# Pre-LayerNorm rotary grouped-query attention plus top-two LoRA expert feed-forward

A Trainium2 kernel in raw Bass, and a series of changes to it. Each change is traced through the code, then its result is given.

Each of the five queues (`sp`, `pool`, `act`, `dve`, `pe`) runs its own stream: a prologue, `step(0, first=True)`, and `step(b)` inside a `Fori` loop, which is `Fori(1, B - 1)` on all but `sp`; a last step and the rest of the last block's work follow in lines left out. A step covers `G` = 4 head groups of `NPOS` = 11 positions, written (g, p) here; it runs attention for block b (group number n = 4b + g), prepares block b + 1, and calls `ffn_task(b - 1, g, p)` for the feed-forward of the block before. In PSUM, `max_ps` and `sc_ps` are used in alternating halves, `a_ps` is shared by the jobs that `a_jobs` lists in order, and the two banks of `f_ps` are shared by the uses in `F_PREP` and `F_FFN`. Counting semaphores alone order the queues: `a_previous` and `f_previous` give the reader that must finish before a shared region is written again, and `a_full` and `f_full` tell readers that it is filled.

## The inputs

The reference program's inputs, by name, type and shape:

~~~text
L0_attn_x: float32 [4, 512, 128]
L0_attn_Wqa: float32 [128, 64]
L0_attn_Wqb: float32 [64, 128]
L0_attn_Wkva: float32 [128, 32]
L0_attn_Wkvb: float32 [32, 64]
L0_attn_Wout: float32 [128, 128]
L0_attn_bout: float32 [128]
L0_ffn_wi: float32 [512, 128]
L0_ffn_bi: float32 [512]
L0_ffn_wo: float32 [128, 512]
L0_ffn_bo: float32 [128]
L0_ffn_lora_A: float32 [8, 16, 128]
L0_ffn_lora_B: float32 [8, 512, 16]
L0_ffn_gate_w: float32 [8, 128]
L0_ffn_gate_b: float32 [8]
~~~

## The kernel

This version passes the check below. Parts that the changes do not touch are left out, as marked.

~~~python
from contextlib import ExitStack
import concourse.bass as bass
from concourse import mybir
ALU = mybir.AluOpType
ACT = mybir.ActivationFunctionType
AX = mybir.AxisListType
F32 = mybir.dt.float32
BF16 = mybir.dt.bfloat16
P = 128
LN_EPS = 1e-5
MASKED = -1e30
SLOTS = 8
MAX_ROW = 48
NPOS = 11
MAX_UNITS = 11
EXP_UNITS = 10
MAX_LEAD = 6
BASE_AT = [(1, 8), (1, 9), (2, 9), (2, 10)]
FIRST_AT = [(2, 4), (2, 5), (2, 9), (2, 10)]
RELU_AT = [(2, 5), (2, 6), (2, 10), (3, 0)]
SECOND_AT = [(2, 7), (2, 7), (3, 0), (3, 1)]
HIDDEN_AT = [(2, 8), (2, 9), (3, 1), (3, 2)]
DOWN_AT = [(3, 3), (3, 4), (3, 5), (3, 6)]
SETUP_IDENT = 3
SETUP = 9
def max_at(n, g, p):
    if p < MAX_UNITS - MAX_LEAD:
        return n + 1, (g + 1) % 4, p + MAX_LEAD
    return n + 2, (g + 2) % 4, p - (MAX_UNITS - MAX_LEAD)
def max_place(k):
    if k == 0:
        return 0, 0, 4, P
    if k < 3:
        return 1, 2 * (k - 1), 2, 2 * P
    if k < 7:
# ... lines 36 to 43 left out
def bass_preln_attention_moe_lora(nc: bass.Bass, x, w_q, w_kv, w_big, rows, tables, y):
    B, _, T, E = x.shape
    S = T * P
    D = 8
    H = E // D
    G = 4
    HG = H // G
    HK = H + G
    QL = w_q.shape[0]
    KVL = w_kv.shape[0]
    NE = 8
    R = P // NE
    FC = 4
    QKV = (HK + G) * D
    SCALE = float(D) ** -0.5
    assert S == 512 and E == P and HG == 4 and T == 4
    with ExitStack() as ctx:
        def sb(name, shape, dt=F32):
            return ctx.enter_context(nc.sbuf_tensor(name, shape, dt))
        def sem(name):
            return ctx.enter_context(nc.semaphore(name))
# ... lines 65 to 149 left out
        max_ps = ctx.enter_context(nc.psum_tensor("max_ps", [P, 2, S], F32))
        sc_ps = ctx.enter_context(nc.psum_tensor("sc_ps", [P, 2, S], F32))
        pv_ps = ctx.enter_context(nc.psum_tensor("pv_ps", [P, S], F32))
        a_ps = ctx.enter_context(nc.psum_tensor("a_ps", [P, S], F32))
        f_ps = ctx.enter_context(nc.psum_tensor("f_ps", [P, 2, S], F32))
# ... lines 155 to 221 left out
        HEAD_START = [(stats2, 1), (hid_done, FC), (ffn_done, 1), (y_done, 1), (y_out, 16)]
        block = ctx.enter_context(nc.Block())
        def a_jobs(first, last):
            jobs = []
            for g in range(G):
                if not (last and g >= 2):
                    jobs += [("q_t", g), ("k_t", g)]
                if g == 2 and not first:
                    jobs += [("u1_t", 0), ("ud_t", 0)]
                if g > 0 and not (last and g == 3):
                    jobs.append(("max_t", g))
                if not (first and g == 0):
                    jobs.append(("out_t", g))
                if g == 0:
                    jobs.append(("max_t", g))
            return jobs
        PRO_JOBS = [("q_t", 0), ("k_t", 0), ("q_t", 1), ("k_t", 1), ("max_t", 0)]
        LAST_JOBS = [("out_t", 0), ("u1_t", 0), ("ud_t", 0)]
        def a_index(b, name, g=0):
            if isinstance(b, int) and b < 0:
                return PRO_JOBS.index((name, g))
            if isinstance(b, int) and b == B:
                return a_index(B - 1, "out_t", 3) + 1 + LAST_JOBS.index((name, g))
            first, last = isinstance(b, int) and b == 0, isinstance(b, int) and b == B - 1
            k = a_jobs(first, last).index((name, g))
            if first:
                return len(PRO_JOBS) + k
            return (b - 1) * len(a_jobs(False, False)) + (len(PRO_JOBS) + len(a_jobs(True, False)) + k)
        def a_previous(b, name, g=0):
# ... lines 251 to 254 left out
                return a_reader(*PRO_JOBS[k - 1])
            if isinstance(b, int) and b == B:
                k = LAST_JOBS.index((name, g))
                return [a_reader("out_t", 4 * B - 2), a_reader("out_t", 4 * B - 1), (ut_done, 2 * B - 1)][k]
            jobs = a_jobs(isinstance(b, int) and b == 0, isinstance(b, int) and b == B - 1)
            k = jobs.index((name, g))
            if k == 0:
                return a_reader("out_t", 4 * b - 2) if not isinstance(b, int) or b else a_reader("max_t", 0)
            before, at = jobs[k - 1]
            if before in ("u1_t", "ud_t"):
                return ut_done, 2 * b - 1 if before == "u1_t" else 2 * b
            return a_reader(before, 4 * b + at + {"q_t": 2, "k_t": 2, "out_t": -1, "max_t": 1}[before])
        def a_reader(name, group):
            return {"q_t": qt_done, "k_t": kt_done, "out_t": att_done, "max_t": maxt_done}[name], group + 1
        F_PREP = [["xn1_t", "qkv1"], ["qkv0"]]
        F_FFN = [["x1", "xn2_t", "logit", "c0", "c0+", "c2", "c2+"],
                 ["att_t", "u", "c1", "c1+", "c3", "c3+", "ffn"]]
        def f_bank(name):
            return 0 if name in F_PREP[0] + F_FFN[0] else 1
        def f_use(b, name):
            bank = f_bank(name)
            if name in F_PREP[bank]:
                ffns = 0 if isinstance(b, int) and b < 2 else b - 2
                preps, k = b, F_PREP[bank].index(name)
            else:
                ffns, k = b, F_FFN[bank].index(name)
                preps = min(b + 3, B) if isinstance(b, int) else b + 3
            return bank, len(F_FFN[bank]) * ffns + (len(F_PREP[bank]) * preps + k)
        def f_previous(b, name):
            bank = f_bank(name)
            if name in F_PREP[bank]:
                k = F_PREP[bank].index(name)
# ... lines 287 to 290 left out
                if isinstance(b, int) and b == 1:
                    return [f_reader(0, F_PREP[bank][-1])]
                return [f_reader(b - 1, F_PREP[bank][-1]), f_reader(b - 3, F_FFN[bank][-1])]
            k = F_FFN[bank].index(name)
            if k > 0:
                return [f_reader(b, F_FFN[bank][k - 1])]
            if isinstance(b, int) and b + 2 >= B:
                return [f_reader(b - 1, F_FFN[bank][-1])]
            return [f_reader(b + 2, F_PREP[bank][-1])]
        def f_reader(b, name):
            if name[0] == "c":
                if name[-1] == "+":
                    return hid_done, FC * (b + 1) + int(name[1]) + 1
                return relu_done, FC * b + int(name[1]) + 1
            return {"xn1_t": (xn1t_done, b + 1), "qkv0": (raw_done, 2 * b + 1), "qkv1": (raw_done, 2 * b + 2),
                    "att_t": (att_t_done, b + 1), "x1": (x1_done, b + 1), "xn2_t": (xn2t_done, b + 1),
                    "u": (u_copied, b + 1), "logit": (logit_read, b + 1), "ffn": (ffn_done, b + 2)}[name]
        def wait_from(eng, semaphore, value):
            if not (isinstance(value, int) and value <= 0):
                eng.wait_ge(semaphore, value)
        def wait_apart(eng, semaphore, value):
            eng.wait_ge(semaphore, value)
            if not isinstance(value, int):
                eng.sem_inc(passed, 1)
        def rotation(t0, t1):
            both = raw[:, t0:t1, 0:HK * D].rearrange("p t (h d) -> p t h d", d=D)
            a, b, cos, sin = (v[:, t0:t1] for v in (rot_a, rot_b, cos_t, sin_t))
            n, h = t1 - t0, D // 2
            return [(a, both, cos.to_broadcast([P, n, HK, D])),
                    (b[:, :, :, 0:h], both[:, :, :, h:D], sin[:, :, :, 0:h].to_broadcast([P, n, HK, h])),
                    (b[:, :, :, h:D], both[:, :, :, 0:h], sin[:, :, :, h:D].to_broadcast([P, n, HK, h]))]
        def rotation_sums(t0, t1):
            return [(rq[:, t0 * H:t1 * H, :].rearrange("p (t h) d -> p t h d", h=H),
                     rot_a[:, t0:t1, 0:H, :], rot_b[:, t0:t1, 0:H, :]),
                    (rk[:, t0 * G:t1 * G, :].rearrange("p (t h) d -> p t h d", h=G),
                     rot_a[:, t0:t1, H:HK, :], rot_b[:, t0:t1, H:HK, :])]
        @block.sync
        def _(sp):
# ... lines 329 to 334 left out
            def load_x(b):
                wait_from(sp, xn1_done, b)
                sp.dma_start(x_sb[:, :, :], x[b]).then_inc(x_in, 16)
            def load_residual(b):
                wait_from(sp, bias_added, b)
                sp.dma_start(x_res[:, :, :], x[b]).then_inc(xres_in, 16)
            def max_rows(n, g):
                sp.wait_ge(maxt_done, n + 1)
                for c in range(2):
                    r = 64 * c + MAX_ROW
                    sp.dma_start(q_t[r:r + 3, g, :, :], max_t[3 * c:3 * c + 3, :, :]).then_inc(max_rows_in, 16)
            def store(b):
                sp.wait_ge(y_done, b + 2)
                sp.dma_start(y[b], y_sb[:, :, :]).then_inc(y_out, 16)
            def step(b, first=False, last=False, load=True):
                for g in range(G):
                    if g == 1:
                        load_residual(b)
                        if load:
                            load_x(b + 2)
                    if not (last and g == 3):
                        max_rows(4 * b + g + 1, (g + 1) % G)
                    if g == 3 and not first:
                        store(b - 1)
            load_x(1)
# ... lines 360 to 368 left out
        def _(pool):
# ... lines 370 to 372 left out
            def done(ins):
                nonlocal n_setup
                ins.then_inc(setup, 1)
                n_setup += 1
# ... lines 377 to 393 left out
            def rstd(stats, n, var, ve, out, chain, k, ready):
                wait_apart(pool, stats, n)
                nc.gpsimd.tensor_scalar(ve[:, :], var[:, :, 1], LN_EPS, None, ALU.add).then_inc(chain, 1)
                pool.wait_ge(chain, k)
                nc.gpsimd.tensor_tensor(out[:, :], ve[:, :], neg_half[:, :], ALU.pow).then_inc(ready, 1)
            def rstd1_of(b):
                rstd(stats1, b + 1, mv1, ve1, rstd1, c_pool, 2 * b if not isinstance(b, int) or b else 1, rstd1_done)
            def rotate_products(b):
                pool.wait_ge(raw_done, 2 * b + 2)
                for out, in0, in1 in rotation(0, T):
                    last = nc.gpsimd.tensor_tensor(out, in0, in1, ALU.mult)
                last.then_inc(c_pool, 1)
# ... lines 406 to 418 left out
            def values(b, g0, g1):
                wait_from(pool, pv_full, 4 * b + g1 - 4)
                wait_apart(pool, raw_done, 2 * b + 2)
                v = raw[:, :, HK * D:QKV].rearrange("p t (g d) -> p t g d", d=D)
                nc.gpsimd.tensor_copy(v_aug[:, :, g0:g1, 0:D], v[:, :, g0:g1, :]).then_inc(v_done, 1)
            def clear_later_keys(n, g, k):
                pr = probs[:, g % 2]
                units = [(4, 0, 4, 0), (8, 4, 8, 0), (8, 4, 8, 384), (10, 8, 10, None)]
                after, u0, u1_, col = units[k]
                wait_apart(pool, exp_done, EXP_UNITS * n + after)
                if col is None:
                    v = pr[:, u0:u1_, :].rearrange("p u (i q) -> p (u i) q", i=2)[:, :, 0:P]
# ... lines 431 to 441 left out
            def rstd2_of(b):
                rstd(stats2, b + 2, mv2, ve2, rstd2, c_pool2, b + 1, rstd2_done)
            def step(b, first=False, last=False):
                for g in range(G):
                    n = 4 * b + g
                    if g == 0 and not last:
                        rstd1_of(b + 1)
                    if g == 1 and not first:
                        rstd2_of(b - 1)
                    if g == 1 and not last:
                        rotate_sums(b + 1)
                    clear_later_keys(n, g, 0)
                    if g == 0 and not first:
                        values(b, 3, 4)
                        add_out_bias(b - 1)
                    if g == 1 and not last:
                        split_rests(b + 1)
                    clear_later_keys(n, g, 1)
                    clear_later_keys(n, g, 2)
                    if g == 0 and not last:
                        rotate_products(b + 1)
                    clear_later_keys(n, g, 3)
                    if g == 3 and not last:
                        values(b + 1, 0, 3)
# ... lines 466 to 469 left out
            values(0, 3, 4)
            step(0, first=True)
            with pool.Fori(1, B - 1) as b:
                step(b)
# ... lines 474 to 477 left out
        def _(act):
            def a_read(b, name, g=0):
                act.wait_ge(a_full, a_index(b, name, g) + 1)
            def raw_copy(b, j):
                bank, k = f_use(b, f"qkv{j}")
                act.wait_ge(f_full[bank], k + 1)
                if j == 0:
                    wait_from(act, rope_done, b)
                    wait_from(act, v_done, 2 * b)
                nc.scalar.activation(raw[:, 2 * j:2 * j + 2, :],
                                     f_ps[:, bank, 0:2 * QKV].rearrange("p (t c) -> p t c", t=2), ACT.Copy)\
                  .then_inc(raw_done, 1)
            def k_t_copy(n, step, slot, g):
                a_read(step, "k_t", slot)
                wait_from(act, sc_full, EXP_UNITS * (n - 3))
                nc.scalar.activation(k_t[0:64, g, 0, :], a_bf[0:64, 0:S], ACT.Copy)
                nc.scalar.activation(k_t[64:P, g, 1, :], a_bf[64:P, 0:S], ACT.Copy).then_inc(kt_done, 1)
            def max_t_copy(n, step, slot):
                a_read(step, "max_t", slot)
                wait_from(act, max_rows_in, 32 * n)
                nc.scalar.activation(max_t[:, :, :], a_bf[0:6, :].rearrange("p (a q) -> p a q", a=2), ACT.Copy)\
                  .then_inc(maxt_done, 1)
            def exp_unit(n, g, k):
                if k == 0:
                    wait_from(act, pv_full, n - 1)
                act.wait_ge(sc_full, EXP_UNITS * n + k + 1)
                nc.scalar.activation(probs[:, g % 2, k, :], sc_ps[:, k % 2, :], ACT.Exp, scale=SCALE)\
                  .then_inc(exp_done, 1)
            def o_copy(n):
                act.wait_ge(pv_full, n + 1)
                wait_from(act, att_done, n)
                nc.scalar.activation(o_sb[:, :], pv_ps[:, :], ACT.Copy).then_inc(o_copied, 1)
            def f_copy(b, name, out, ready):
                bank, k = f_use(b, name)
                act.wait_ge(f_full[bank], k + 1)
                nc.scalar.activation(out[:, :], f_ps[:, bank, :], ACT.Copy).then_inc(ready, 1)
            def a_copy(b, name, out):
                a_read(b + 1, name)
                nc.scalar.activation(out[:, :], a_ps[:, :], ACT.Copy).then_inc(ut_done, 1)
            def router_exp(b):
                act.wait_ge(logit_done, b + 1)
                nc.scalar.activation(ex[:, :, :], logit[:, :, :], ACT.Exp).then_inc(ex_done, 1)
            def relu(b, c):
                bank, k = f_use(b, f"c{c}")
                act.wait_ge(f_full[bank], k + 1)
                act.wait_ge(hid_done, FC * (b + 1))
                nc.scalar.activation(relu1[:, c, :], f_ps[:, bank, :], ACT.Relu, bias=bi[:, c:c + 1])\
                  .then_inc(relu_done, 1)
            def ffn_task(b, g, p):
                if (g, p) == (1, 4):
                    f_copy(b, "xn2_t", xn2_t, xn2t_done)
                if (g, p) == (1, 7):
                    router_exp(b)
                if (g, p) == (1, 6):
                    f_copy(b, "u", u, u_copied)
                if (g, p) == (2, 3):
                    a_copy(b, "u1_t", u1_t)
                if (g, p) == (2, 5):
                    a_copy(b, "ud_t", ud_t)
                if (g, p) in RELU_AT:
                    relu(b, RELU_AT.index((g, p)))
            def step(b, first=False, last=False):
                for g in range(G):
                    n = 4 * b + g
                    for p in range(NPOS):
                        if p == (7 if g or first else 8) and not (last and g == 3):
                            max_t_copy(n + 1, b, g)
                        if p == 2 and not (last and g >= 2):
                            k_t_copy(n + 2, b, g, (g + 2) % G)
                        if p < EXP_UNITS:
                            exp_unit(n, g, p)
                        if g == 0 and p == 5 and not last:
                            f_copy(b + 1, "xn1_t", xn1_t, xn1t_done)
                        if p == 4 and not (first and g == 0):
                            o_copy(n - 1)
                        if g == 0 and not last:
                            if p == 7:
                                raw_copy(b + 1, 0)
                            if p == 8:
                                raw_copy(b + 1, 1)
                        if not first:
                            ffn_task(b - 1, g, p)
            act.wait_ge(wqkv_ps, 1)
            nc.scalar.activation(wqkv[:, :], max_ps[:, 0, 0:QKV], ACT.Copy).then_inc(wqkv_done, 1)
            f_copy(0, "xn1_t", xn1_t, xn1t_done)
            raw_copy(0, 0)
            raw_copy(0, 1)
# ... lines 565 to 568 left out
            act.wait_ge(big_in, 32)
            step(0, first=True)
            with act.Fori(1, B - 1) as b:
                step(b)
# ... lines 573 to 578 left out
        def _(dve):
# ... lines 580 to 587 left out
            def normalise(xs, mv, rs, out, tiles, ready):
# ... lines 589 to 591 left out
                if t == T - 1:
                    last.then_inc(ready, 1)
            def stats1_of(b):
                dve.wait_ge(x_in, 16 * (b + 1))
                norm_stats(x_sb, st1, mv1, c_prep, b + 1, stats1)
            def normalise1(b, half):
                dve.wait_ge(rstd1_done, b + 1)
                wait_from(dve, xn1t_done, b)
                normalise(x_sb, mv1, rstd1, xn1, range(2 * half, 2 * half + 2), xn1_done)
# ... lines 601 to 611 left out
            def high_q(b):
                dve.wait_ge(rope_done, b + 1)
                wait_from(dve, qt_done, 4 * b)
                nc.vector.tensor_copy(q_slots[:, :, 0:3, :], rq[:, :, :].rearrange("p r (o d) -> p r o d", o=1)
                                      .to_broadcast([P, T * H, 3, D])).then_inc(high_done, 1)
# ... lines 617 to 622 left out
            def rests_first():
                dve.wait_ge(high_done, 1)
                nc.vector.tensor_tensor(rest_q[:, :, :], rq[:, :, :], q_slots[:, :, 0, :], ALU.subtract).then_inc(rest_done, 1)
                dve.wait_ge(high_done, 2)
                nc.vector.tensor_tensor(rest_k[:, :, :], rk[:, :, :], k_slots[:, :, 0, 2, :], ALU.subtract).then_inc(rest_done, 1)
            def mid_q(b):
                dve.wait_ge(rest_done, 2 * b + 1)
                nc.vector.tensor_copy(q_slots[:, :, 3:6:2, :], rest_q[:, :, :].rearrange("p r (o d) -> p r o d", o=1)
                                      .to_broadcast([P, T * H, 2, D])).then_inc(mid_done, 1)
# ... lines 632 to 637 left out
            def low_q(b):
                dve.wait_ge(mid_done, 2 * b + 1)
                nc.vector.tensor_tensor(q_slots[:, :, 4, :], rest_q[:, :, :], q_slots[:, :, 3, :], ALU.subtract)\
                  .then_inc(parts_done, 1)
# ... lines 642 to 646 left out
            def q_t_copy(n, step, slot, g):
                dve.wait_ge(a_full, a_index(step, "q_t", slot) + 1)
                wait_from(dve, sc_full, EXP_UNITS * (n - 3))
                nc.vector.tensor_copy(q_t[:, g, :, :].rearrange("p a q -> p (a q)"), a_bf[:, :])\
                  .then_inc(qt_done, 1)
            def max_unit(n, g, k):
                t, h0, nh, width = max_place(k)
                dve.wait_ge(max_full, MAX_UNITS * n + k + 1)
                if k == 0:
                    wait_from(dve, max_parts_done, n)
                src = max_ps[:, (g + k) % 2, 0:nh * width].rearrange("p (h k) -> p h k", h=nh)
                nc.vector.tensor_reduce(neg_max[:, t, h0:h0 + nh], src, AX.X, ALU.max, negate=True)\
                  .then_inc(max_done, 1)
            def split_max(n):
                dve.wait_ge(max_done, MAX_UNITS * (n + 1))
                wait_from(dve, maxt_done, n)
                nc.vector.tensor_copy(max_parts[:, :, :, 0], neg_max[:, :, :]).then_inc(c_max, 1)
                dve.wait_ge(c_max, 3 * n + 1)
                nc.vector.tensor_tensor(max_rest[:, :, :], neg_max[:, :, :], max_parts[:, :, :, 0], ALU.subtract)\
                  .then_inc(c_max, 1)
                dve.wait_ge(c_max, 3 * n + 2)
                nc.vector.tensor_copy(max_parts[:, :, :, 1], max_rest[:, :, :]).then_inc(c_max, 1)
                dve.wait_ge(c_max, 3 * n + 3)
                nc.vector.tensor_tensor(max_parts[:, :, :, 2], max_rest[:, :, :], max_parts[:, :, :, 1], ALU.subtract)\
                  .then_inc(max_parts_done, 1)
            def normalise_att(n, b, step, slot, g):
                dve.wait_ge(a_full, a_index(step, "out_t", slot) + 1)
                v = a_ps[:, :].rearrange("p (t h d) -> p t h d", t=T, h=HG)
                nc.vector.reciprocal(rcp[:, :, :], v[:, :, :, D]).then_inc(c_att, 1)
                dve.wait_ge(c_att, n + 1)
                if g == 0:
                    wait_from(dve, att_t_done, b)
                nc.vector.tensor_tensor(att[:, :, HG * g:HG * g + HG, :], v[:, :, :, 0:D],
                                        rcp[:, :, :].rearrange("p t (h o) -> p t h o", o=1)
                                        .to_broadcast([P, T, HG, D]), ALU.mult).then_inc(att_done, 1)
            def att_t_copy(b):
                bank, k = f_use(b, "att_t")
                dve.wait_ge(f_full[bank], k + 1)
                nc.vector.tensor_copy(att_t[:, :], f_ps[:, bank, :]).then_inc(att_t_done, 1)
            def residual(b):
                bank, k = f_use(b, "x1")
                dve.wait_ge(f_full[bank], k + 1)
                dve.wait_ge(bias_added, b + 1)
                dve.wait_ge(y_done, b + 1)
                nc.vector.tensor_tensor(x1[:, :, :], f_ps[:, bank, :].rearrange("p (t d) -> p t d", t=T),
                                        x_bias[:, :, :], ALU.add).then_inc(x1_done, 1)
            def stats2_of(b):
                dve.wait_ge(x1_done, b + 1)
                norm_stats(x1, st2, mv2, c_ffn, (ROUTER_CHAIN + 1) * b + 1, stats2)
            def normalise2(b, half):
                dve.wait_ge(rstd2_done, b + 1)
                normalise(x1, mv2, rstd2, xn2, range(2 * half, 2 * half + 2), xn2_done)
            def over(a):
                return a[:, :].rearrange("p (t o) -> p t o", o=1).to_broadcast([P, T, NE])
            ROUTER_CHAIN = 13
            def linked(b, i):
                dve.wait_ge(c_ffn, (ROUTER_CHAIN + 1) * b + (i + 1))
            def link(ins):
                ins.then_inc(c_ffn, 1)
            rank = rank_row.rearrange("p (o e) -> p o e", o=1).to_broadcast([P, T, NE])
            def router_logits(b):
                bank, k = f_use(b, "logit")
                dve.wait_ge(f_full[bank], k + 1)
                nc.vector.tensor_tensor(logit[:, :, :], f_ps[:, bank, 0:T * NE].rearrange("p (t e) -> p t e", t=T),
                                        gate_b_row.rearrange("p (o e) -> p o e", o=1).to_broadcast([P, T, NE]),
                                        ALU.add).then_inc(logit_read, 1)
                dve.wait_ge(logit_read, b + 1)
                link(nc.vector.tensor_reduce(lmax[:, :], logit[:, :, :], AX.X, ALU.max))
                linked(b, 1)
                nc.vector.tensor_tensor(logit[:, :, :], logit[:, :, :], over(lmax), ALU.subtract)\
                  .then_inc(logit_done, 1)
            def router_best(b):
# ... lines 719 to 728 left out
            def router_first(b):
                linked(b, 5)
                link(nc.vector.tensor_tensor(hot1[:, :, :], tie[:, :, :], over(tmax), ALU.is_equal))
                nc.vector.reciprocal(ersum[:, :], esum[:, :])
            def router_others(b):
                linked(b, 6)
                link(nc.vector.scalar_tensor_tensor(out=ex[:, :, :], in0=hot1[:, :, :], scalar=-2.0,
                                                    in1=ex[:, :, :], op0=ALU.mult, op1=ALU.add))
                linked(b, 7)
                link(nc.vector.tensor_reduce(top2[:, :], ex[:, :, :], AX.X, ALU.max))
            def router_next(b):
                linked(b, 8)
                link(nc.vector.tensor_tensor(tie[:, :, :], ex[:, :, :], over(top2), ALU.is_equal))
                link(nc.vector.tensor_tensor(tsum[:, :], top1[:, :], top2[:, :], ALU.add))
            def router_second(b):
                linked(b, 12)
                link(nc.vector.tensor_tensor(hot2[:, :, :], tie[:, :, :], over(tmax), ALU.is_equal))
                nc.vector.tensor_tensor(gate[:, :], tsum[:, :], ersum[:, :], ALU.mult)
                linked(b, 13)
                nc.vector.tensor_tensor(hot_d[:, :, :], hot2[:, :, :], hot1[:, :, :], ALU.subtract).then_inc(hot_done, 1)
            def low_rank(b, expert):
                dve.wait_ge(u_copied, b + 1)
                if expert == 0:
                    linked(b, 6)
                else:
                    dve.wait_ge(hot_done, b + 1)
                out, hot = ((u1, hot1), (ud, hot_d))[expert]
                nc.vector.tensor_tensor(out[:, :, :, :], u[:, :].rearrange("p (t e r) -> p t e r", t=T, e=NE),
                                        hot[:, :, :].rearrange("p t (e o) -> p t e o", o=1)
                                        .to_broadcast([P, T, NE, R]), ALU.mult).then_inc(u_done, 1)
            def hidden(b, c):
                bank, k = f_use(b, f"c{c}+")
                dve.wait_ge(f_full[bank], k + 1)
                nc.vector.scalar_tensor_tensor(out=hid[:, c, :], in0=f_ps[:, bank, :], scalar=neg_bi[:, c:c + 1],
                                               in1=relu1[:, c, :], op0=ALU.max, op1=ALU.add).then_inc(hid_done, 1)
            def add_out_const(b):
                bank, k = f_use(b, "ffn")
                dve.wait_ge(f_full[bank], k + 1)
                nc.vector.tensor_tensor(ffn[:, :, :], f_ps[:, bank, :].rearrange("p (t d) -> p t d", t=T),
                                        out_const[:, :].rearrange("p (o d) -> p o d", o=1).to_broadcast([P, T, E]),
                                        ALU.add).then_inc(ffn_done, 1)
            def output(b):
                dve.wait_ge(ffn_done, b + 2)
                dve.wait_ge(y_out, 16 * (b + 1))
                for t in range(T):
                    last = nc.vector.scalar_tensor_tensor(out=y_sb[:, t, :], in0=ffn[:, t, :], scalar=gate[:, t:t + 1],
                                                          in1=x1[:, t, :], op0=ALU.mult, op1=ALU.add)
                last.then_inc(y_done, 1)
            def ffn_task(b, g, p):
                if (g, p) == (0, 8):
                    att_t_copy(b)
                if (g, p) == (0, 10):
                    residual(b)
                if (g, p) == (1, 0):
                    stats2_of(b)
                if (g, p) == (1, 2):
                    normalise2(b, 0)
                if (g, p) == (1, 3):
                    normalise2(b, 1)
                if (g, p) in ROUTER_AT:
                    task, *args = ROUTER_AT[g, p]
                    task(b, *args)
                if (g, p) in HIDDEN_AT:
                    hidden(b, HIDDEN_AT.index((g, p)))
                if (g, p) == (3, 8):
                    add_out_const(b)
                if (g, p) == (3, 9):
                    output(b)
            def step(b, first=False, last=False):
                for g in range(G):
                    n = 4 * b + g
                    for p in range(NPOS):
                        if p == 5 and not (last and g == 3):
                            split_max(n + 1)
                        if (g, p) == (0, 0) and not last:
                            stats1_of(b + 1)
                        m, place, k = max_at(n, g, p)
                        if not (last and (g == 3 or g == 2 and k < MAX_LEAD)):
                            max_unit(m, place, k)
                        if p == 0 and not (last and g >= 2):
                            q_t_copy(n + 2, b, g, (g + 2) % G)
                        if p == (9 if g else 5) and not (first and g == 0):
                            normalise_att(n - 1, b if g else b - 1, b, g, (g - 1) % G)
                        if not last and (g, p) in PREP_AT:
                            task, *args = PREP_AT[g, p]
                            task(b + 1, *args)
                        if not first:
                            ffn_task(b - 1, g, p)
            ROUTER_AT = {(1, 7): [router_logits], (1, 8): [router_best], (1, 9): [router_ties, 3], (1, 10): [router_first],
                         (2, 0): [low_rank, 0], (2, 1): [router_others], (2, 2): [router_next],
                         (2, 3): [router_ties, 10], (2, 4): [router_second], (2, 5): [low_rank, 1]}
            PREP_AT = {(0, 2): [normalise1, 0], (0, 3): [normalise1, 1], (1, 4): [high_q], (1, 6): [high_k],
                       (1, 7): [mid_q], (1, 8): [mid_k], (1, 9): [low_q], (1, 10): [low_k]}
            stats1_of(0)
            nc.vector.memset(q_parts[:, :, MAX_ROW:], 0.0)
            nc.vector.memset(k_parts[:, :, :, MAX_ROW:MAX_ROW + 3], 1.0)
            nc.vector.memset(k_parts[:, :, :, MAX_ROW + 3:], 0.0)
# ... lines 826 to 847 left out
            for k in range(MAX_LEAD):
                max_unit(1, 1, k)
            step(0, first=True)
            with dve.Fori(1, B - 1) as b:
                step(b)
# ... lines 853 to 858 left out
        def _(pe):
            def a_write(step, name, g=0):
                wait_from(pe, *a_previous(step, name, g))
            def f_write(b, name):
                for semaphore, value in f_previous(b, name):
                    pe.wait_ge(semaphore, value)
                return f_bank(name)
            def project(b, j):
                bank = f_write(b, f"qkv{j}")
                pe.wait_ge(xn1t_done, b + 1)
                for i in range(2):
                    t = 2 * j + i
                    last = nc.tensor.matmul(f_ps[:, bank, i * QKV:(i + 1) * QKV], xn1_t[:, t * P:(t + 1) * P], wqkv[:, :],
                                            start=True, stop=True)
                last.then_inc(f_full[bank], 1)
            def xn1_transpose(b):
                f_transpose(b, "xn1_t", lambda t: xn1[:, t, :], xn1_done, b + 1)
# ... lines 876 to 891 left out
            def max_unit(n, g, k):
                t, h0, nh, width = max_place(k)
                if k == 0:
                    pe.wait_ge(qt_done, n + 1)
                    pe.wait_ge(kt_done, n + 1)
                wait_from(pe, max_done, MAX_UNITS * n + k - 1)
                bank = max_ps[:, (g + k) % 2, 0:nh * width].rearrange("p (h k) -> p h k", h=nh)
                for i in range(nh):
                    h = h0 + i
                    nc.tensor.matmul(bank[:, i, :], q_t[:, g, h // 2, t * P:(t + 1) * P], k_t[:, g, h % 2, 0:width],
                                     start=i == 0, stop=False, skip_group_check=True)
                nc.tensor.matmul(bank[:, :, width - P:width], ident_b[:, :], mask_b[:, 0:nh, :],
                                 start=False, stop=True, skip_group_check=True).then_inc(max_full, 1)
            def max_transpose(n, step, slot):
# ... lines 906 to 912 left out
                last.then_inc(a_full, 1)
            def exp_unit(n, g, k):
                if k == 0:
                    pe.wait_ge(max_rows_in, 32 * (n + 1))
                wait_from(pe, exp_done, EXP_UNITS * n + k - 1)
                for h, j, col in exp_place(k):
                    last = nc.tensor.matmul(sc_ps[:, k % 2, col:col + S - j * P], k_t[:, g, h % 2, j * P:(j + 1) * P],
                                            q_t[:, g, h // 2, j * P:S], start=True, stop=True)
                last.then_inc(sc_full, 1)
            def weigh_values(n, b, g, k):
                j = (0, 1, 3, 2)[k]
                if k == 0:
                    wait_from(pe, o_copied, n)
                    pe.wait_ge(v_done, 2 * b + (2 if g == G - 1 else 1))
                pe.wait_ge(masked, 4 * n + k + 1)
                for h in range(HG):
# ... lines 929 to 940 left out
            def f_transpose(b, name, src, ready, value):
                bank = f_write(b, name)
                pe.wait_ge(ready, value)
                for t in range(T):
                    last = nc.tensor.transpose(f_ps[:, bank, t * P:(t + 1) * P], src(t), ident_f[:, :])
                last.then_inc(f_full[bank], 1)
            def token_major(b, name, lhs, rhs, width, ready, value):
                bank = f_write(b, name)
                pe.wait_ge(ready, value)
                for t in range(T):
                    last = nc.tensor.matmul(f_ps[:, bank, t * width:(t + 1) * width], lhs[:, t * P:(t + 1) * P], rhs,
                                            start=True, stop=True)
                last.then_inc(f_full[bank], 1)
            def u_transpose(b, name, src, ready):
                a_write(b + 1, name)
                pe.wait_ge(u_done, ready)
                for t in range(T):
                    last = nc.tensor.transpose(a_ps[:, t * P:(t + 1) * P],
                                               src[:, t, :, :].rearrange("p e r -> p (e r)"), ident_f[:, :])
                last.then_inc(a_full, 1)
            def base(b, c):
                bank = f_write(b, f"c{c}")
                nc.tensor.matmul(f_ps[:, bank, :], wi_t[:, c, :], xn2_t[:, :], start=True, stop=False, skip_group_check=True)
            def first_expert(b, c):
                bank = f_bank(f"c{c}")
                pe.wait_ge(ut_done, 2 * b + 1)
                nc.tensor.matmul(f_ps[:, bank, :], lb_t[:, c, :], u1_t[:, :], start=False, stop=False,
                                 skip_group_check=True).then_inc(f_full[bank], 1)
            def second_expert(b, c):
                bank = f_write(b, f"c{c}+")
                pe.wait_ge(ut_done, 2 * b + 2)
                nc.tensor.matmul(f_ps[:, bank, :], lb_t[:, c, :], ud_t[:, :], start=False, stop=True,
                                 skip_group_check=True).then_inc(f_full[bank], 1)
            def down(b, t):
                if t == 0:
                    f_write(b, "ffn")
                    pe.wait_ge(hid_done, FC * (b + 2))
                bank, _ = f_use(b, "ffn")
                for c in range(FC):
                    last = nc.tensor.matmul(f_ps[:, bank, t * P:(t + 1) * P], hid[:, c, t * P:(t + 1) * P],
                                            wo_t[:, c, :], start=c == 0, stop=c == FC - 1)
                if t == T - 1:
                    last.then_inc(f_full[bank], 1)
            def ffn_task(b, g, p):
                if (g, p) == (0, 8):
                    f_transpose(b, "att_t", lambda t: att[:, t, :, :].rearrange("p h d -> p (h d)"), att_done, 4 * (b + 1))
                if (g, p) == (0, 9):
                    token_major(b, "x1", att_t, wout, P, att_t_done, b + 1)
                if (g, p) == (1, 4):
                    f_transpose(b, "xn2_t", lambda t: xn2[:, t, :], xn2_done, b + 1)
                if (g, p) == (1, 5):
                    token_major(b, "logit", xn2_t, gate_t, NE, xn2t_done, b + 1)
                    token_major(b, "u", xn2_t, la_t, P, xn2t_done, b + 1)
                if (g, p) == (2, 2):
                    u_transpose(b, "u1_t", u1, 2 * b + 1)
                if (g, p) == (2, 5):
                    u_transpose(b, "ud_t", ud, 2 * b + 2)
                for c in range(FC):
                    if (g, p) == BASE_AT[c]:
                        base(b, c)
                    if (g, p) == FIRST_AT[c]:
                        first_expert(b, c)
                    if (g, p) == SECOND_AT[c]:
                        second_expert(b, c)
                if (g, p) in DOWN_AT:
                    down(b, DOWN_AT.index((g, p)))
            def step(b, first=False, last=False):
                for g in range(G):
                    n = 4 * b + g
                    for p in range(NPOS):
                        if p == (9 if g else 5) and not (first and g == 0):
                            out_transpose(n - 1, b, g)
                        m, place, k = max_at(n, g, p)
                        if not (last and (g == 3 or g == 2 and k < MAX_LEAD)):
                            max_unit(m, place, k)
                        if p < EXP_UNITS:
                            exp_unit(n, g, p)
                        if p < T and not (first and g == 0):
                            weigh_values(n - 1, b if g else b - 1, (g - 1) % G, p)
                        if not (last and g >= 2):
                            if p == 0:
                                q_transpose(b + (g >= 2), b, g, (g + 2) % G)
                            if p == 1:
                                k_transpose(b + (g >= 2), b, g, (g + 2) % G)
                        if p == (6 if g or first else 7) and not (last and g == 3):
                            max_transpose(n + 1, b, g)
                        if g == 0 and not last:
                            if p == 4:
                                xn1_transpose(b + 1)
                            if p == 6:
                                project(b + 1, 0)
                            if p == 7:
                                project(b + 1, 1)
                        if not first:
                            ffn_task(b - 1, g, p)
            pe.wait_ge(small_in, 32)
# ... lines 1037 to 1074 left out
def kernel(**inputs):
# ... lines 1076 to 1080 left out
    B, S, E = x.shape
    T = S // P
    G, D = 4, 8
    H = E // D
    NE, R, _ = w["L0_ffn_lora_A"].shape
    F = w["L0_ffn_wi"].shape[0]
    FC = F // P
# ... lines 1088 to 1095 left out
    def by_token(a):
        return a.reshape(T, P, D).transpose(1, 0, 2).reshape(P, T * D)
    rank = np.tile(np.arange(NE, 0, -1, dtype=np.float32), (P, 1))
# ... lines 1099 to 1116 left out
    args = [nc.dram_tensor(k, v.shape, mybir.dt.from_np(v.dtype), kind="ExternalInput").ap() for k, v in arrays.items()]
    y = nc.dram_tensor("y", (B, P, T, E), F32, kind="ExternalOutput").ap()
# ... lines 1119 to 1122 left out
~~~

## The check

Each version is built for the chip and then run in the instruction-level simulator with its race detector on. The run must end, and the outputs must be finite and agree with the reference within bounds. A version can fail by a data race (a PSUM bank conflict among them), a semaphore race, a deadlock, NaN or inf, wrong values, a read of memory that it has not written, or a refusal by the build. The simulator fills memory that was never written with NaN and refuses most reads of bytes that still belong to an earlier tile.

## Change 1, to the kernel above

~~~diff
--- before.py
+++ after.py
@@ -16,8 +16,8 @@
 EXP_UNITS = 10
 MAX_LEAD = 6
 BASE_AT = [(1, 8), (1, 9), (2, 9), (2, 10)]
-FIRST_AT = [(2, 4), (2, 5), (2, 9), (2, 10)]
-RELU_AT = [(2, 5), (2, 6), (2, 10), (3, 0)]
+FIRST_AT = [(2, 3), (2, 4), (2, 9), (2, 10)]
+RELU_AT = [(2, 4), (2, 5), (2, 10), (3, 0)]
 SECOND_AT = [(2, 7), (2, 7), (3, 0), (3, 1)]
 HIDDEN_AT = [(2, 8), (2, 9), (3, 1), (3, 2)]
 DOWN_AT = [(3, 3), (3, 4), (3, 5), (3, 6)]
@@ -530,7 +530,7 @@
                     router_exp(b)
                 if (g, p) == (1, 6):
                     f_copy(b, "u", u, u_copied)
-                if (g, p) == (2, 3):
+                if (g, p) == (2, 2):
                     a_copy(b, "u1_t", u1_t)
                 if (g, p) == (2, 5):
                     a_copy(b, "ud_t", ud_t)
@@ -542,10 +542,10 @@
                     for p in range(NPOS):
                         if p == (7 if g or first else 8) and not (last and g == 3):
                             max_t_copy(n + 1, b, g)
+                        if p < EXP_UNITS:
+                            exp_unit(n, g, p)
                         if p == 2 and not (last and g >= 2):
                             k_t_copy(n + 2, b, g, (g + 2) % G)
-                        if p < EXP_UNITS:
-                            exp_unit(n, g, p)
                         if g == 0 and p == 5 and not last:
                             f_copy(b + 1, "xn1_t", xn1_t, xn1t_done)
                         if p == 4 and not (first and g == 0):
@@ -991,7 +991,7 @@
                 if (g, p) == (1, 5):
                     token_major(b, "logit", xn2_t, gate_t, NE, xn2t_done, b + 1)
                     token_major(b, "u", xn2_t, la_t, P, xn2t_done, b + 1)
-                if (g, p) == (2, 2):
+                if (g, p) == (2, 1):
                     u_transpose(b, "u1_t", u1, 2 * b + 1)
                 if (g, p) == (2, 5):
                     u_transpose(b, "ud_t", ud, 2 * b + 2)
~~~

The change moves the `u1_t` transpose and copy, and the first two `FIRST_AT` and `RELU_AT` places, one position earlier, and puts `exp_unit` before `k_t_copy` on `act`. Two things are to be checked: whether `first_expert` finds `ut_done` raised by work queued ahead of anything it holds back, and whether the `kt_done` that `u_transpose` awaits can rise before `pe` issues its next `exp_unit`.

`first_expert(0, 0)`, now at (2, 3) of step 1, waits for `ut_done` 1, which `a_copy` raises on `act` at (2, 2). On `act` that copy stands behind `exp_unit(6, 2, 2)`, whose scores `pe` issues at (2, 2), and it needs the transpose from (2, 1). Both are ahead of (2, 3) on `pe`, so this wait holds back nothing that it needs.

At (2, 1) `u_transpose` calls `a_write`. The job before `("u1_t", 0)` in `a_jobs` is `("k_t", 2)`, so `a_previous` returns `kt_done` with 4·1 + 2 + 2 + 1 = 9. The ninth increment belongs to `k_t_copy(8, ...)` on `act` at p 2. The diff puts `exp_unit(6, 2, 2)` ahead of it, and that needs `sc_full` 10·6 + 2 + 1 = 63.

By (2, 1) `pe` has issued units 0 and 1 of group 6, which makes 62. Unit 2 stands at (2, 2), behind `u_transpose`. So `pe` waits for the ninth `kt_done`, `act` holds that copy behind the 63rd `sc_full`, and the 63rd lies behind the wait of `pe`.

Verdict: it deadlocks.

Result: the version deadlocked.

~~~text
DeadlockException: Deadlock detected!
simulate(): machine quiescent with 7 timeline(s) still parked — deadlock:
  Core 0: ACT waits for PE, PE waits for ACT.
  The program has branches, so an instruction said to be still to come may never run.
  Core 0: ACT is stuck at I-764 (Activation, kernel.py:504): sc_full (Sem121) is 62 and must be >= 63. PE I-2800 (Matmult, kernel.py:919) adds 1 on each pass of its loop, and PE is stuck in that loop at I-3280; 79 more instructions would add to it.
  Core 0: PE is stuck at I-3280 (RegisterAlu, just before kernel.py:958): kt_done (Sem136) is 8 and must be >= 9. ACT I-598 (Activation, kernel.py:494) adds 1 on each pass of its loop, and ACT is stuck in that loop at I-764; 5 more instructions would add to it.
[cut]
~~~

## Change 2, to the kernel above

~~~diff
--- before.py
+++ after.py
@@ -16,8 +16,8 @@
 EXP_UNITS = 10
 MAX_LEAD = 6
 BASE_AT = [(1, 8), (1, 9), (2, 9), (2, 10)]
-FIRST_AT = [(2, 4), (2, 5), (2, 9), (2, 10)]
-RELU_AT = [(2, 5), (2, 6), (2, 10), (3, 0)]
+FIRST_AT = [(2, 3), (2, 4), (2, 9), (2, 10)]
+RELU_AT = [(2, 4), (2, 5), (2, 10), (3, 0)]
 SECOND_AT = [(2, 7), (2, 7), (3, 0), (3, 1)]
 HIDDEN_AT = [(2, 8), (2, 9), (3, 1), (3, 2)]
 DOWN_AT = [(3, 3), (3, 4), (3, 5), (3, 6)]
@@ -530,7 +530,7 @@
                     router_exp(b)
                 if (g, p) == (1, 6):
                     f_copy(b, "u", u, u_copied)
-                if (g, p) == (2, 3):
+                if (g, p) == (2, 2):
                     a_copy(b, "u1_t", u1_t)
                 if (g, p) == (2, 5):
                     a_copy(b, "ud_t", ud_t)
@@ -991,7 +991,7 @@
                 if (g, p) == (1, 5):
                     token_major(b, "logit", xn2_t, gate_t, NE, xn2t_done, b + 1)
                     token_major(b, "u", xn2_t, la_t, P, xn2t_done, b + 1)
-                if (g, p) == (2, 2):
+                if (g, p) == (2, 1):
                     u_transpose(b, "u1_t", u1, 2 * b + 1)
                 if (g, p) == (2, 5):
                     u_transpose(b, "ud_t", ud, 2 * b + 2)
~~~

The change moves the `u1_t` transpose, its copy, and the first two `FIRST_AT` and `RELU_AT` places one position earlier. Two things are to be checked: whether the `kt_done` that `u_transpose` awaits at (2, 1) rises without needing anything `pe` issues later, and whether `ut_done` and `f_full` still rise in the order that `first_expert` and `relu` await at their new places.

In step 1 `u_transpose` at (2, 1) waits for `kt_done` 4·1 + 2 + 2 + 1 = 9, since `("k_t", 2)` precedes `("u1_t", 0)` in `a_jobs`. `k_t_copy(8, ...)` raises it on `act` at p 2, ahead of `exp_unit(6, 2, 2)`. That copy needs the `k_t` transpose, issued at p 1 before `ffn_task`, and `sc_full` 10·(8 − 3) = 50. To reach it `act` passes unit 1, `sc_full` 62, which `pe` issues earlier in (2, 1). `u_done` 1 comes from `low_rank(0, 0)` at (2, 0). In the last step the preceding job is `("out_t", 1)`, read by `normalise_att` at (1, 9). Nothing later on `pe` is needed.

`a_copy` at (2, 2) follows unit 2 on `act`, whose scores `pe` issues at (2, 2), so `ut_done` rises without `first_expert` at (2, 3). The calls at (2, 3) and (2, 4) raise `f_full` for `c0` in bank 0 and `c1` in bank 1. `relu` awaits those counts at (2, 4) and (2, 5), and `second_expert` at (2, 7) still follows `relu_done`.

Verdict: it passes the check.

Result: the version passed the check.

## Change 3, to the kernel above

~~~diff
--- before.py
+++ after.py
@@ -775,8 +775,6 @@
                                                           in1=x1[:, t, :], op0=ALU.mult, op1=ALU.add)
                 last.then_inc(y_done, 1)
             def ffn_task(b, g, p):
-                if (g, p) == (0, 8):
-                    att_t_copy(b)
                 if (g, p) == (0, 10):
                     residual(b)
                 if (g, p) == (1, 0):
@@ -800,14 +798,12 @@
                     for p in range(NPOS):
                         if p == 5 and not (last and g == 3):
                             split_max(n + 1)
-                        if (g, p) == (0, 0) and not last:
-                            stats1_of(b + 1)
                         m, place, k = max_at(n, g, p)
                         if not (last and (g == 3 or g == 2 and k < MAX_LEAD)):
                             max_unit(m, place, k)
-                        if p == 0 and not (last and g >= 2):
+                        if p == 1 and not (last and g >= 2):
                             q_t_copy(n + 2, b, g, (g + 2) % G)
-                        if p == (9 if g else 5) and not (first and g == 0):
+                        if p == (8 if g else 6) and not (first and g == 0):
                             normalise_att(n - 1, b if g else b - 1, b, g, (g - 1) % G)
                         if not last and (g, p) in PREP_AT:
                             task, *args = PREP_AT[g, p]
~~~

The change drops the calls of `att_t_copy` and `stats1_of` from the `dve` step, and moves `q_t_copy` and `normalise_att` by one position. Two things are to be checked: whether `att_t_done` and `stats1` still reach every value that `pe` and `pool` await, and whether `normalise_att` and `q_t_copy`, at their new places, wait only on `a_full` counts that `pe` can reach without later `dve` work.

`pool` runs `rstd1_of(1)` in group 0 of `step(0, first=True)`, and it awaits `stats1` 2. `stats1_of(0)` in the `dve` prologue serves count 1; the count for block b + 1 came from `stats1_of(b + 1)` at (0, 0), which the diff deletes. The call that raised `att_t_done` is deleted too, but `pe` first awaits that in `token_major(0, "x1", ...)` at (0, 9) of step 1. `step(0, first=True)` calls no `ffn_task`, so `stats1` is met first.

`q_t_copy` at p 1 awaits the transpose that `pe` issues at p 0, and `dve` reaches it after `max_full` of p 1, raised ahead of the `k_t` transpose that awaits `qt_done`. `normalise_att` at p 8 awaits `out_transpose`, first in position 9 of `pe`; in groups 1 to 3 `pe` needs from `dve` at p 8 the `max_done` of p 6 and, for `base` at (1, 8), the `logit_read` of (1, 7), both raised before. In group 0 `normalise_att` follows, at p 6, the `out_transpose` of (0, 5). Neither closes a circle.

With `stats1` held at 1, `pool` never raises `rstd1_done` to 2. `dve` stops in `normalise1(1, 0)` at (0, 2), `xn1_done` never reaches 2, and `pe` stops in `xn1_transpose(1)` at (0, 4).

Verdict: it deadlocks.

Result: the version deadlocked.

~~~text
DeadlockException: Deadlock detected!
simulate(): machine quiescent with 25 timeline(s) still parked — deadlock:
  core 0 I-1195: parked on SemWait { wait: SyncWait { sync_type: semaphore, id: 128, ant_name: Some("rstd1_done"), wait_mode: sem_ge_imm, wait_value: Some(2), wait_reg: None }, receive_overhead_ns: 11 }
  core 0 I-169: parked on SemWait { wait: SyncWait { sync_type: semaphore, id: 127, ant_name: Some("stats1"), wait_mode: sem_ge_imm, wait_value: Some(2), wait_reg: None }, receive_overhead_ns: 35 }
  core 0 I-171: parked on DeviceAcquire { device: Engine { engine: Pool, component: WAIT_STAGE }, role: OTHER, parts: DeviceParts { mask: 65535, mode: 0 } }
  core 0 I-173: parked on DeviceAcquire { device: Engine { engine: Pool, component: WAIT_STAGE }, role: OTHER, parts: DeviceParts { mask: 65535, mode: 0 } }
[cut]
~~~

## Change 4, to the kernel above

~~~diff
--- before.py
+++ after.py
@@ -991,7 +991,7 @@
                 if (g, p) == (1, 5):
                     token_major(b, "logit", xn2_t, gate_t, NE, xn2t_done, b + 1)
                     token_major(b, "u", xn2_t, la_t, P, xn2t_done, b + 1)
-                if (g, p) == (2, 2):
+                if (g, p) == (2, 1):
                     u_transpose(b, "u1_t", u1, 2 * b + 1)
                 if (g, p) == (2, 5):
                     u_transpose(b, "ud_t", ud, 2 * b + 2)
~~~

The change moves the `u1_t` transpose on `pe` from position (2, 2) to (2, 1) and leaves its copy on `act` at (2, 3). Two things are to be checked: whether `a_ps` is still written in the order that `a_jobs` lists, and whether the `kt_done` and `u_done` counts awaited by `u_transpose` can rise before `pe` issues its work of position (2, 2).

In group 2 `pe` issues `q_transpose` at p 0, `k_transpose` at p 1, `u_transpose` for `u1_t` in the `ffn_task` that ends (2, 1), `ud_t` at (2, 5), `max_transpose` at p 6 and `out_transpose` at p 9. `a_jobs` lists `q_t`, `k_t`, `u1_t`, `ud_t`, `max_t`, `out_t`. The counts of `a_index` therefore keep their meaning, and `ud_t` waits through `a_previous` for the `ut_done` of `a_copy` at (2, 3).

In step 1 the transpose needs `kt_done` 9 from `k_t_copy(8, ...)`, which `act` runs at p 2 before `exp_unit(6, 2, 2)`. Ahead of it on `act` is unit 1, `sc_full` 62, issued by `pe` in (2, 1) before `ffn_task`. The copy itself needs the `k_t` transpose, also issued there, and `sc_full` 50.

`u_done` 1 comes from `low_rank(0, 0)` on `dve` at (2, 0), behind a `max_unit` that needs only the matmuls of (2, 0). In the last step `("out_t", 1)` precedes `u1_t`, and `normalise_att` at (1, 9) reads it. No wait reaches into the work of (2, 2).

Verdict: it passes the check.

Result: the version passed the check.

## Change 5, on top of change 4

~~~diff
--- before.py
+++ after.py
@@ -267,8 +267,8 @@
         def a_reader(name, group):
             return {"q_t": qt_done, "k_t": kt_done, "out_t": att_done, "max_t": maxt_done}[name], group + 1
         F_PREP = [["xn1_t", "qkv1"], ["qkv0"]]
-        F_FFN = [["x1", "xn2_t", "logit", "c0", "c0+", "c2", "c2+"],
-                 ["att_t", "u", "c1", "c1+", "c3", "c3+", "ffn"]]
+        F_FFN = [["x1", "xn2_t", "logit", "u1_t", "c0", "c0+", "c2", "c2+"],
+                 ["att_t", "u", "ud_t", "c1", "c1+", "c3", "c3+", "ffn"]]
         def f_bank(name):
             return 0 if name in F_PREP[0] + F_FFN[0] else 1
         def f_use(b, name):
@@ -304,7 +304,8 @@
                 return relu_done, FC * b + int(name[1]) + 1
             return {"xn1_t": (xn1t_done, b + 1), "qkv0": (raw_done, 2 * b + 1), "qkv1": (raw_done, 2 * b + 2),
                     "att_t": (att_t_done, b + 1), "x1": (x1_done, b + 1), "xn2_t": (xn2t_done, b + 1),
-                    "u": (u_copied, b + 1), "logit": (logit_read, b + 1), "ffn": (ffn_done, b + 2)}[name]
+                    "u": (u_done, 2 * b + 2), "logit": (logit_read, b + 1), "u1_t": (ut_done, 2 * b + 1),
+                    "ud_t": (ut_done, 2 * b + 2), "ffn": (ffn_done, b + 2)}[name]
         def wait_from(eng, semaphore, value):
             if not (isinstance(value, int) and value <= 0):
                 eng.wait_ge(semaphore, value)
@@ -511,9 +512,6 @@
                 bank, k = f_use(b, name)
                 act.wait_ge(f_full[bank], k + 1)
                 nc.scalar.activation(out[:, :], f_ps[:, bank, :], ACT.Copy).then_inc(ready, 1)
-            def a_copy(b, name, out):
-                a_read(b + 1, name)
-                nc.scalar.activation(out[:, :], a_ps[:, :], ACT.Copy).then_inc(ut_done, 1)
             def router_exp(b):
                 act.wait_ge(logit_done, b + 1)
                 nc.scalar.activation(ex[:, :, :], logit[:, :, :], ACT.Exp).then_inc(ex_done, 1)
@@ -528,12 +526,10 @@
                     f_copy(b, "xn2_t", xn2_t, xn2t_done)
                 if (g, p) == (1, 7):
                     router_exp(b)
-                if (g, p) == (1, 6):
-                    f_copy(b, "u", u, u_copied)
-                if (g, p) == (2, 3):
-                    a_copy(b, "u1_t", u1_t)
+                if (g, p) == (2, 1):
+                    f_copy(b, "u1_t", u1_t, ut_done)
                 if (g, p) == (2, 5):
-                    a_copy(b, "ud_t", ud_t)
+                    f_copy(b, "ud_t", ud_t, ut_done)
                 if (g, p) in RELU_AT:
                     relu(b, RELU_AT.index((g, p)))
             def step(b, first=False, last=False):
@@ -991,7 +987,7 @@
                 if (g, p) == (1, 5):
                     token_major(b, "logit", xn2_t, gate_t, NE, xn2t_done, b + 1)
                     token_major(b, "u", xn2_t, la_t, P, xn2t_done, b + 1)
-                if (g, p) == (2, 1):
+                if (g, p) == (2, 2):
                     u_transpose(b, "u1_t", u1, 2 * b + 1)
                 if (g, p) == (2, 5):
                     u_transpose(b, "ud_t", ud, 2 * b + 2)
~~~

The change lists `u1_t` and `ud_t` as uses of the `f_ps` banks, copies them with `f_copy`, drops the copy of `u`, and returns the `u1_t` transpose to (2, 2). Two things are to be checked: whether `u_transpose` writes the bank and raises the semaphore that `f_copy` awaits, and whether `low_rank` has a source and a wait that some engine still supplies.

`u_transpose` still calls `a_write`, writes `a_ps` and ends with `last.then_inc(a_full, 1)`. `f_copy(0, "u1_t", u1_t, ut_done)` reads `f_ps` and awaits `f_full[0]` 2·3 + 3 + 1 = 10, one more than the nine uses up to `logit`. Bank and semaphore do not match. `low_rank` keeps `dve.wait_ge(u_copied, b + 1)`, while the diff deletes `f_copy(b, "u", u, u_copied)`, so its source and its increment are gone too.

These faults lie at (2, 0) and later, and a third is met before them. At (1, 8) of step 1 `base(0, 0)` calls `f_write` for `"c0"`. In `F_FFN[0]` the name before it is now `"u1_t"`, so `f_previous` returns `ut_done` 1.

`act` would raise `ut_done` at (2, 1), behind `exp_unit(5, 1, 9)`, which needs `sc_full` 10·5 + 9 + 1 = 60. `pe` has issued units 0 to 8 of group 5, 59 in all, and unit 9 stands at (1, 9), behind the wait in `base`. `pe` waits for `act`, and `act` waits for `pe`.

Verdict: it deadlocks.

Result: the version deadlocked.

~~~text
DeadlockException: Deadlock detected!
simulate(): machine quiescent with 11 timeline(s) still parked — deadlock:
  Core 0: ACT waits for PE, PE waits for ACT.
  The program has branches, so an instruction said to be still to come may never run.
  Core 0: ACT is stuck at I-741 (Activation, kernel.py:505): sc_full (Sem121) is 59 and must be >= 60. PE I-2796 (Matmult, kernel.py:915) adds 1 on each pass of its loop, and PE is stuck in that loop at I-3195; 79 more instructions would add to it.
  Core 0: PE is stuck at I-3195 (Matmult, kernel.py:959): ut_done (Sem150) is 0 and must be >= 1. ACT I-760 (Activation, kernel.py:514) would add 1, but comes 6 instructions after I-741, where ACT is stuck; 5 more instructions would add to it.
[cut]
~~~
